# First raw-Bass version of the fused layernorm, 16-head causal attention and top-1 expert block, with hand-placed semaphores and rotating PSUM banks

A Trainium2 kernel in raw Bass, reviewed for correctness before it was run.

## The reference

~~~python
import numpy as np
import jax
import jax.numpy as jnp
def _softmax(x, axis=-1):
    return jax.nn.softmax(x, axis=axis)
def _gelu(x):
    return jax.nn.gelu(x, approximate=True)
def _silu(x):
    return jax.nn.silu(x)
def _sigmoid(x):
    return jax.nn.sigmoid(x)
def _layernorm(x, axis=-1, eps=1e-05):
    m = jnp.mean(x, axis=axis, keepdims=True)
    v = jnp.var(x, axis=axis, keepdims=True)
    return (x - m) / jnp.sqrt(v + eps)
def _scatter_add(tgt, idx, src, axis=0):
    return tgt.at[idx].add(src)
def _segment_sum(src, seg, n):
    return jax.ops.segment_sum(src, seg, n)
kernel_name = 'mk_prb_d1_jaxref_r4_1e84d6'
def setup_inputs(seed: int=0):
    np.random.seed(seed)
    _w = jnp.asarray
    def _L0_attn_setup():
        import jax, jax.numpy as jnp
        import numpy as np
        N_HEADS = 16
        HEAD_DIM = 64
        ROPE_THETA = 10000.0
        EPS = 1e-06
        def _rmsnorm(x, w):
            rms = jnp.sqrt(jnp.mean(jnp.square(x), axis=-1, keepdims=True) + EPS)
            return x / rms * w
        def _rope(x, cos, sin):
            x1, x2 = jnp.split(x, 2, axis=-1)
            return jnp.concatenate([x1 * cos - x2 * sin, x1 * sin + x2 * cos], axis=-1)
        key = jax.random.key(seed)
        ks = jax.random.split(key, 3)
        B, T, C = (2, 512, 256)
        x = jax.random.normal(ks[0], (B, T, C), dtype=jnp.float32)
        wqkv = jax.random.normal(ks[1], (3 * N_HEADS * HEAD_DIM, C), dtype=jnp.float32) * C ** (-0.5)
        wo = jax.random.normal(ks[2], (C, N_HEADS * HEAD_DIM), dtype=jnp.float32) * (N_HEADS * HEAD_DIM) ** (-0.5)
        q_norm_w = jnp.ones((HEAD_DIM,), dtype=jnp.float32)
        k_norm_w = jnp.ones((HEAD_DIM,), dtype=jnp.float32)
        return {'x': x, 'wqkv': wqkv, 'wo': wo, 'q_norm_w': q_norm_w, 'k_norm_w': k_norm_w}
    _L0_attn_in = _L0_attn_setup()
    def _L0_ffn_setup():
        import jax, jax.numpy as jnp
        import numpy as np
        B, S, H, E = (2, 2048, 256, 8)
        SCALE = 0.5
        key = jax.random.key(seed)
        k1, k2 = jax.random.split(key)
        x = jax.random.normal(k1, (B, S, H), dtype=jnp.float32)
        gate_w = jax.random.normal(k2, (E, H), dtype=jnp.float32) * 0.02
        coeff = SCALE * (1.0 + 0.05 * jnp.arange(E, dtype=jnp.float32))
        expert_w = coeff[:, None, None] * jnp.eye(H, dtype=jnp.float32)
        return {'x': x, 'gate_w': gate_w, 'expert_w': expert_w}
    _L0_ffn_in = _L0_ffn_setup()
    _d = {'L0_attn_x': _L0_attn_in['x'], 'L0_attn_wqkv': _L0_attn_in['wqkv'], 'L0_attn_wo': _L0_attn_in['wo'], 'L0_attn_q_norm_w': _L0_attn_in['q_norm_w'], 'L0_attn_k_norm_w': _L0_attn_in['k_norm_w'], 'L0_ffn_gate_w': _L0_ffn_in['gate_w'], 'L0_ffn_expert_w': _L0_ffn_in['expert_w']}
    _x0 = _d['L0_attn_x']
    _d['L0_attn_x'] = jax.random.normal(jax.random.fold_in(jax.random.key(seed), 1), (16, 512, 256), dtype=_x0.dtype)
    del _x0
    return _d
def reference(L0_attn_x, L0_attn_wqkv, L0_attn_wo, L0_attn_q_norm_w, L0_attn_k_norm_w, L0_ffn_gate_w, L0_ffn_expert_w):
    def _L0_attn_ref(x, wqkv, wo, q_norm_w, k_norm_w):
        import jax, jax.numpy as jnp
        import numpy as np
        N_HEADS = 16
        HEAD_DIM = 64
        ROPE_THETA = 10000.0
        EPS = 1e-06
        def _rmsnorm(x, w):
            rms = jnp.sqrt(jnp.mean(jnp.square(x), axis=-1, keepdims=True) + EPS)
            return x / rms * w
        def _rope(x, cos, sin):
            x1, x2 = jnp.split(x, 2, axis=-1)
            return jnp.concatenate([x1 * cos - x2 * sin, x1 * sin + x2 * cos], axis=-1)
        B, T, C = x.shape
        H, D = (N_HEADS, HEAD_DIM)
        qkv = jnp.einsum('btc,oc->bto', x, wqkv)
        q, k, v = jnp.split(qkv, 3, axis=-1)
        def to_heads(t):
            return t.reshape(B, T, H, D).transpose(0, 2, 1, 3)
        q, k, v = (to_heads(q), to_heads(k), to_heads(v))
        q = _rmsnorm(q, q_norm_w)
        k = _rmsnorm(k, k_norm_w)
        inv_freq = 1.0 / ROPE_THETA ** (jnp.arange(0, D, 2, dtype=jnp.float32) / D)
        freqs = jnp.arange(T, dtype=jnp.float32)[:, None] * inv_freq
        cos, sin = (jnp.cos(freqs), jnp.sin(freqs))
        q = _rope(q, cos, sin)
        k = _rope(k, cos, sin)
        scale = D ** (-0.5)
        attn = jnp.einsum('bhtd,bhsd->bhts', q, k) * scale
        causal = jnp.tril(jnp.ones((T, T), dtype=bool))
        attn = jnp.where(causal, attn, -jnp.inf)
        attn = jax.nn.softmax(attn.astype(jnp.float32), axis=-1).astype(q.dtype)
        out = jnp.einsum('bhts,bhsd->bhtd', attn, v)
        out = out.transpose(0, 2, 1, 3).reshape(B, T, H * D)
        return jnp.einsum('bte,ce->btc', out, wo)
    def _L0_ffn_ref(x, gate_w, expert_w):
        import jax, jax.numpy as jnp
        import numpy as np
        B, S, H, E = (2, 2048, 256, 8)
        SCALE = 0.5
        scores = jnp.einsum('bsh,eh->bse', x, gate_w)
        chosen = jnp.argmax(scores, axis=-1)
        onehot = jax.nn.one_hot(chosen, gate_w.shape[0], dtype=x.dtype)
        expert_out = jnp.einsum('bsh,efh->bsef', x, expert_w)
        return x + jnp.einsum('bsef,bse->bsf', expert_out, onehot)
    x = L0_attn_x
    xn = _layernorm(x, axis=-1)
    x = x + _L0_attn_ref(xn, L0_attn_wqkv, L0_attn_wo, L0_attn_q_norm_w, L0_attn_k_norm_w) + _L0_ffn_ref(xn, L0_ffn_gate_w, L0_ffn_expert_w)
    return x
_drawn_inputs = setup_inputs
def setup_inputs(seed=0):
    import zlib
    import numpy as np
    out = dict(_drawn_inputs(seed))
    spreads = {'L0_attn_q_norm_w': (1.0, 0.6), 'L0_attn_k_norm_w': (1.0, 0.6)}
    factors = {}
    for name, (base, spread) in spreads.items():
        noise = np.random.default_rng([zlib.crc32(name.encode()), seed]).standard_normal(out[name].shape)
        drawn = base * np.exp(spread * noise) if base else spread * noise
        out[name] = jnp.asarray(drawn.astype(out[name].dtype))
    for name, factor in factors.items():
        out[name] = (out[name] * factor).astype(out[name].dtype)
    return out
~~~

## The kernel

A first version; none has passed the check yet.

The kernel keeps all weights in SBUF as float32r high and low parts, and streams 16 batches through five engines. It works on one pair of heads at a time and overlaps the next pair's QKV, RoPE and RMS work with the current pair's softmax. Three shared PSUM banks rotate under `g_free` tokens, while scores, transposed probabilities and outputs have banks of their own. Each consumer counts its waits in `Seen` and subtracts them with `settle()`, so the same code serves unrolled and looped trips.

~~~python
from contextlib import ExitStack
from types import SimpleNamespace
import numpy as np
import concourse.bass as bass
from concourse import mybir
from concourse.alu_op_type import AluOpType as ALU
ACT = mybir.ActivationFunctionType
AX = mybir.AxisListType
F32 = mybir.dt.float32
F32R = mybir.dt.float32r
BF16 = mybir.dt.bfloat16
U32 = mybir.dt.uint32
P = 128
HEADS = 16
D = 64
PAIRS = HEADS // 2
SCALE = D ** -0.5
RMS_EPS = 1e-6
LN_EPS = 1e-5
MASKED = -1e30
TERMS = ((0, 0), (0, 1), (1, 0))
def banks(at_start, at_end):
    if at_start:
        return SimpleNamespace(qt=0, kt=1, ot=2, proj=(2, 0), exp=(1, 2), qkv=(0, 1, 2, 0))
    if at_end:
        return SimpleNamespace(qt=0, kt=1, ot=2, exp=(0, 1), xt=(2, 0), qkv=(0, 1, 2, 0), gate=1)
    return SimpleNamespace(qt=0, kt=1, ot=2, exp=(0, 1), qkv=(2, 0, 1, 2))
FIRST_BANKS = SimpleNamespace(xt=(2, 0), gate=0, qkv=(1, 2, 0, 1))
class Seen:
    def __init__(self, eng):
        self.eng, self.n = eng, {}
    def __call__(self, sem, by=1):
        self.n[sem] = self.n.get(sem, 0) + by
        return self.n[sem]
    def settle(self):
        for sem, n in self.n.items():
            self.eng.sem_inc(sem, -n)
        self.n = {}
def block_program(nc, x, wqkv_t, wo_t, norm_w, rope_cos, rope_sin, gate_t, expert_t, out):
    B, T, C = x.shape
    NT = T // P
    NC = C // P
    E = gate_t.shape[2]
    NI = 2 * NT
    PW = 2 * D
    assert PW == P and E == PAIRS and C == 2 * P and T == 512
    x_rows = x.rearrange("b (t p) c -> b p t c", p=P)
    out_rows = out.rearrange("b (t p) c -> b p t c", p=P)
    with ExitStack() as ctx:
        def sb(name, shape, dt=F32):
            return ctx.enter_context(nc.sbuf_tensor(name, shape, dt))
        def sem(name):
            return ctx.enter_context(nc.semaphore(name))
        w_qkv = sb("w_qkv", [P, 2, NC, PAIRS, 3 * PW], F32R)
        w_exp = sb("w_exp", [P, 2, NC, E, C], F32R)
        w_out = sb("w_out", [P, 2, PAIRS, C], F32R)
        w_gate = sb("w_gate", [P, 2, NC, E], F32R)
        t_cos = sb("t_cos", [P, NT, 2, D])
        t_sin = sb("t_sin", [P, NT, 2, D])
        nw = sb("nw", [P, 2, D])
        ident = sb("ident", [P, P])
        ident_b = sb("ident_b", [P, P], BF16)
        mask_b = sb("mask_b", [P, P], BF16)
        expert_no = sb("expert_no", [P, E])
        expert_no_i = sb("expert_no_i", [P, E], mybir.dt.int32)
        neg_half = sb("neg_half", [P, NI * 2])
        xin = sb("xin", [P, NT, C])
        xn = sb("xn", [P, NT, C])
        out_sb = xn
        res = sb("res", [P, NT, C])
        acc = sb("acc", [P, NT, C])
        xn_t = sb("xn_t", [P, 2, NC, T], F32R)
        o_t = sb("o_t", [P, 2, PAIRS, T], F32R)
        ln_stat = sb("ln_stat", [P, NT, 6])
        ln_mv = sb("ln_mv", [P, NT, 2])
        ln_ve = sb("ln_ve", [P, NT])
        ln_rstd = sb("ln_rstd", [P, NT])
        top = sb("top", [P, NT, 8])
        top_i = sb("top_i", [P, NT, 8], U32)
        chosen = sb("chosen", [P, NT])
        onehot = sb("onehot", [P, NT, E])
        scores_g = sb("scores_g", [P, NT, E])
        work = sb("work", [P, 5, NT * 2 * PW])
        qk = work[:, 0, :].rearrange("p (t n) -> p t n", t=NT)
        qk_cos = work[:, 1, :].rearrange("p (t n) -> p t n", t=NT)
        qk_sin = work[:, 2, :].rearrange("p (t n) -> p t n", t=NT)
        qk_sq = work[:, 3, :].rearrange("p (t n) -> p t n", t=NT)
        qk_rot = work[:, 4, :].rearrange("p (t n) -> p t n", t=NT)
        v = sb("v", [P, PAIRS, NT, PW])
        ss = sb("ss", [P, NT, 4])
        ms = sb("ms", [P, NT, 4])
        rms_inv = sb("rms_inv", [P, NT, 4])
        q_scale = sb("q_scale", [P, NT, 2])
        q_t = sb("q_t", [P, T])
        k_t = sb("k_t", [P, T])
        prob = sb("prob", [P, 2, T])
        prob_t = sb("prob_t", [P, 2, T])
        neg_max = sb("neg_max", [P, NT, 2])
        bias = sb("bias", [P, NT, 2])
        row_sum = sb("row_sum", [P, NT, 2])
        row_inv = sb("row_inv", [P, NT, 2])
        o_rows = prob[:, 0, :].rearrange("p (t n) -> p t n", t=NT)
        ps_g = [ctx.enter_context(nc.psum_tensor(f"ps_g{i}", [P, 512], F32)) for i in range(3)]
        ps_s = [ctx.enter_context(nc.psum_tensor(f"ps_s{i}", [P, 512], F32)) for i in range(2)]
        ps_p = [ctx.enter_context(nc.psum_tensor(f"ps_p{i}", [P, 512], F32)) for i in range(2)]
        ps_o = ctx.enter_context(nc.psum_tensor("ps_o", [P, 512], F32))
        s = SimpleNamespace(**{name: sem(name) for name in (
            "consts_sp const_pool const_self w_split w_split_act w_free "
            "x_loaded x_free x_var x_rstd xn_pe xn_pool res_done xt_act xt_dve xnt_act xnt_dve "
            "gate_dve onehot_self qkv_act qk_dve qk_cos_pool ss_pool rms_self qk_rot_self qk_rot_pe rms_dve "
            "qt_act kt_dve qt_pe kt_pe ot_act ot_dve exp_dve proj_dve out_ready out_stored out_last "
            "scores_dve bias_act prob_pe pt_act pt_dve prob_t_act prob_t_dve o_dve o_pe ot_hi_pe ot_lo_pe "
            "dve_self acc_self start_pe"
        ).split()})
        g_free = [sem(f"g_free{i}") for i in range(3)]
        block = ctx.enter_context(nc.Block())
        ITEMS = [(h, i) for i in (1, 3, 2, 0) for h in range(2)]
        BY_ACT = {m for m in range(NI) if m % 2 == 0}
        QKV_STEP = {1: 0, 2: 1, 3: 2, 4: 3}
        QKV_STEP_NEXT = {4: 0, 5: 1, 6: 2, 7: 3}
        XT_STEP, GATE_STEP = 1, 8
        def batches(eng, batch):
            batch(0, True, False)
            with eng.Fori(1, B - 1) as b:
                batch(b, False, False)
            batch(B - 1, False, True)
        def pairs(eng, pair):
            pair(0, PAIRS - 1, 1)
            with eng.Fori(1, PAIRS - 1) as hp:
                pair(hp, hp - 1, hp + 1)
            pair(PAIRS - 1, PAIRS - 2, 0)
        def is_int(hp, n):
            return isinstance(hp, int) and hp == n
        WCH = 2 * 3 * PW * 3
        def weight_chunks():
            yield w_gate[:, :, :, :].rearrange("p a c e -> p a (c e)"), gate_t.rearrange("p c e -> p (c e)")
            for c in range(NC):
                for hp in range(0, PAIRS, 4):
                    yield (w_qkv[:, :, c, hp:hp + 4, :].rearrange("p a h n -> p a (h n)"),
                           wqkv_t[:, c, hp:hp + 4, :].rearrange("p h n -> p (h n)"))
            for c in range(NC):
                yield (w_exp[:, :, c, :, :].rearrange("p a e n -> p a (e n)"),
                       expert_t[:, c, :, :].rearrange("p e n -> p (e n)"))
            yield (w_out[:, :, :, :].rearrange("p a h n -> p a (h n)"), wo_t.rearrange("p h n -> p (h n)"))
        @block.sync
        def _(sp):
            seen = Seen(sp)
            for dst, src in ((nw[:, :, :], norm_w), (xin[:, :, :], x_rows[0]), (t_cos[:, :, 0, :], rope_cos),
                             (t_sin[:, :, 0, :], rope_sin)):
                sp.dma_start(dst, src).then_inc(s.consts_sp, 16)
            flat = work[:, :, :].rearrange("p a n -> p (a n)")
            for n, (dst, src) in enumerate(weight_chunks()):
                if n >= 2:
                    sp.wait_ge(s.w_free, seen(s.w_free))
                size = src.free_size()
                sp.dma_start(flat[:, (n % 2) * WCH:(n % 2) * WCH + size], src).then_inc(s.w_split, 16)
            seen.settle()
            def batch(b, first, last):
                if not last:
                    sp.wait_ge(s.x_free, seen(s.x_free))
                    sp.dma_start(xin[:, :, :], x_rows[b + 1]).then_inc(s.x_loaded, 16)
                if not first:
                    sp.wait_ge(s.out_ready, seen(s.out_ready))
                    sp.dma_start(out_rows[b - 1], out_sb[:, :, :]).then_inc(s.out_stored, 16)
                seen.settle()
            batches(sp, batch)
            sp.wait_ge(s.out_ready, 1)
            sp.dma_start(out_rows[B - 1], out_sb[:, :, :]).then_inc(s.out_last, 16)
            sp.wait_ge(s.out_last, 16)
        @block.gpsimd
        def _(pool):
            seen = Seen(pool)
            pool.memset(ident[:, :], 0.0).then_inc(s.const_self, 1)
            pool.memset(ident_b[:, :], 0.0).then_inc(s.const_self, 1)
            pool.memset(mask_b[:, :], 0.0).then_inc(s.const_self, 1)
            pool.memset(neg_half[:, :], -0.5).then_inc(s.const_self, 1)
            pool.iota(expert_no_i[:, :], [[1, E]], base=0, channel_multiplier=0).then_inc(s.const_self, 1)
            pool.wait_ge(s.const_self, 5)
            for m in (ident, ident_b):
                pool.affine_select(out=m[:, :], in_=m[:, :], compare_op=ALU.not_equal, fill=1.0,
                                   base=0, pattern=[[-1, P]], channel_multiplier=1)
            pool.affine_select(out=mask_b[:, :], in_=mask_b[:, :], compare_op=ALU.is_ge, fill=MASKED,
                               base=0, pattern=[[-1, P]], channel_multiplier=1).then_inc(s.start_pe, 1)
            pool.tensor_copy(expert_no[:, :], expert_no_i[:, :]).then_inc(s.const_pool, 1)
            def layernorm():
                pool.wait_ge(s.x_var, seen(s.x_var))
                pool.tensor_tensor(ln_rstd[:, :], ln_ve[:, :], neg_half[:, 0:NT], ALU.pow).then_inc(s.x_rstd, 1)
                pool.wait_ge(s.xn_pool, seen(s.xn_pool))
                pool.tensor_tensor(res[:, :, :], xin[:, :, :], xn[:, :, :], ALU.add).then_inc(s.res_done, 1)
            def rotate(t):
                pool.wait_ge(s.qk_cos_pool, seen(s.qk_cos_pool))
                half = [y[:, t, :].rearrange("p (h two d) -> p h two d", two=2, d=D // 2)
                        for y in (qk_cos, qk_sin, qk_rot)]
                for a in range(2):
                    r = pool.tensor_tensor(half[2][:, :, a, :], half[0][:, :, a, :], half[1][:, :, 1 - a, :], ALU.add)
                return r
            def finish_qk(last_rot):
                last_rot.then_inc(s.qk_rot_self, 1)
                pool.wait_ge(s.ss_pool, seen(s.ss_pool))
                pool.tensor_tensor(rms_inv[:, :, :], ms[:, :, :],
                                   neg_half[:, :].rearrange("p (t n) -> p t n", t=NT), ALU.pow).then_inc(s.rms_self, 1)
                pool.wait_ge(s.rms_self, seen(s.rms_self))
                pool.wait_ge(s.qk_rot_self, seen(s.qk_rot_self))
                k_rot = qk_rot[:, :, PW:].rearrange("p t (h d) -> p t h d", d=D)
                pool.tensor_tensor(k_rot, k_rot, rms_inv[:, :, 2:4].unsqueeze(3).to_broadcast([P, NT, 2, D]), ALU.mult)\
                    .then_inc(s.qk_rot_pe, 1)
            def qkv_next():
                for t in range(NT):
                    r = rotate(t)
                finish_qk(r)
            layernorm()
            qkv_next()
            seen.settle()
            def batch(b, first, last):
                def pair(hp, hp_prev, hp_next):
                    at_end = is_int(hp, PAIRS - 1)
                    if at_end and not last:
                        layernorm()
                    if not (at_end and last):
                        qkv_next()
                    seen.settle()
                pairs(pool, pair)
            batches(pool, batch)
        @block.scalar
        def _(act):
            seen = Seen(act)
            def xt_hi(g):
                for c in range(NC):
                    act.wait_ge(s.xt_act, seen(s.xt_act))
                    act.activation(xn_t[:, 0, c, :], ps_g[g.xt[c]][:, :], ACT.Copy).then_inc(s.xnt_act, 1)
            def take_qkv(t, hp, g):
                ps = ps_g[g.qkv[t]]
                act.wait_ge(s.qkv_act, seen(s.qkv_act))
                act.activation(qk[:, t, :], ps[:, 0:2 * PW], ACT.Copy).then_inc(s.qk_dve, 1)
                act.activation(qk_sq[:, t, :], ps[:, 0:2 * PW], ACT.Square).then_inc(s.qk_dve, 1)
                act.activation(v[:, hp, t, :], ps[:, 2 * PW:3 * PW], ACT.Copy).then_inc(g_free[g.qkv[t]], 1)
            xt_hi(FIRST_BANKS)
            for t in range(NT):
                take_qkv(t, 0, FIRST_BANKS)
            seen.settle()
            def ot_hi(hp, g):
                act.wait_ge(s.ot_act, seen(s.ot_act))
                act.activation(o_t[:, 0, hp, :], ps_g[g.ot][:, :], ACT.Copy).then_inc(s.ot_dve, 1)
            def batch(b, first, last):
                def pair(hp, hp_prev, hp_next):
                    at_start, at_end = is_int(hp, 0), is_int(hp, PAIRS - 1)
                    g = banks(at_start, at_end)
                    act.wait_ge(s.qt_act, seen(s.qt_act))
                    act.activation(q_t[:, :], ps_g[g.qt][:, :], ACT.Copy).then_inc(g_free[g.qt], 1)
                    if not (at_start and first):
                        ot_hi(hp_prev, g)
                    steps = QKV_STEP_NEXT if at_end else QKV_STEP
                    for step in range(NI + 2):
                        if step < NI:
                            h, i = ITEMS[step]
                            act.wait_ge(s.bias_act, seen(s.bias_act))
                            act.activation(prob[:, step % 2, 0:(i + 1) * P], ps_s[step % 2][:, 0:(i + 1) * P], ACT.Exp,
                                           bias=bias[:, i, h:h + 1], scale=q_scale[:, i, h:h + 1],
                                           accum_out=row_sum[:, i, h:h + 1]).then_inc(s.prob_pe, 1)
                        if at_end and not last and step == XT_STEP:
                            xt_hi(g)
                        if step in steps and not (at_end and last):
                            take_qkv(steps[step], hp_next, g)
                        m = step - 1
                        if m in BY_ACT:
                            w = (ITEMS[m][1] + 1) * P
                            act.wait_ge(s.pt_act, seen(s.pt_act))
                            act.activation(prob_t[:, m % 2, 0:w], ps_p[m % 2][:, 0:w], ACT.Copy).then_inc(s.prob_t_act, 1)
                    seen.settle()
                pairs(act, pair)
            batches(act, batch)
            ot_hi(PAIRS - 1, banks(True, False))
        @block.tensor
        def _(pe):
            seen = Seen(pe)
            def product(ps, lhs, rhs, parts=NC):
                n = 0
                for c in range(parts):
                    for a, b in TERMS:
                        r = pe.matmul(ps, lhs(a, c), rhs(b, c), start=(n == 0), stop=(n == 3 * parts - 1))
                        n += 1
                return r
            def bank(i):
                pe.wait_ge(g_free[i], seen(g_free[i]))
                return ps_g[i]
            def xt(g):
                pe.wait_ge(s.xn_pe, seen(s.xn_pe))
                for c in range(NC):
                    ps = bank(g.xt[c])
                    for t in range(NT):
                        r = pe.transpose(ps[:, t * P:(t + 1) * P], xn[:, t, c * P:(c + 1) * P], ident[:, :])
                    r.then_inc(s.xt_act, 1)
            def gate(g):
                ps = bank(g.gate)
                for t in range(NT):
                    rows = slice(t * P, (t + 1) * P)
                    r = product(ps[:, t * E:(t + 1) * E], lambda a, c: xn_t[:, a, c, rows], lambda b, c: w_gate[:, b, c, :])
                r.then_inc(s.gate_dve, 1)
            def qkv(t, hp, g):
                rows = slice(t * P, (t + 1) * P)
                product(bank(g.qkv[t])[:, 0:3 * PW], lambda a, c: xn_t[:, a, c, rows], lambda b, c: w_qkv[:, b, c, hp, :])\
                    .then_inc(s.qkv_act, 1)
            def experts(hp, g):
                for half in range(2):
                    ps = bank(g.exp[half])
                    for t in (2 * half, 2 * half + 1):
                        rows = slice(t * P, (t + 1) * P)
                        r = product(ps[:, (t % 2) * C:(t % 2 + 1) * C], lambda a, c: xn_t[:, a, c, rows],
                                    lambda b, c: w_exp[:, b, c, hp, :])
                    r.then_inc(s.exp_dve, 1)
            def ot(g):
                pe.wait_ge(s.o_pe, seen(s.o_pe))
                ps = bank(g.ot)
                for t in range(NT):
                    r = pe.transpose(ps[:, t * P:(t + 1) * P], o_rows[:, t, :], ident[:, :])
                r.then_inc(s.ot_act, 1)
            def proj(g):
                for half in range(2):
                    ps = bank(g.proj[half])
                    for t in (2 * half, 2 * half + 1):
                        rows = slice(t * P, (t + 1) * P)
                        r = product(ps[:, (t % 2) * C:(t % 2 + 1) * C], lambda a, c: o_t[:, a, c, rows],
                                    lambda b, c: w_out[:, b, c, :], PAIRS)
                    r.then_inc(s.proj_dve, 1)
            for i in range(3):
                pe.sem_inc(g_free[i], 1)
            pe.wait_ge(s.start_pe, seen(s.start_pe))
            pe.wait_ge(s.w_split_act, seen(s.w_split_act))
            xt(FIRST_BANKS)
            gate(FIRST_BANKS)
            for t in range(NT):
                qkv(t, 0, FIRST_BANKS)
            seen.settle()
            def scores(m):
                h, i = ITEMS[m]
                rows, w = slice(h * D, (h + 1) * D), (i + 1) * P
                ps = ps_s[m % 2]
                pe.matmul(ps[:, 0:w], q_t[rows, i * P:w], k_t[rows, 0:w], start=True, stop=False)
                pe.matmul(ps[:, i * P:w], ident_b[:, :], mask_b[:, :], start=False, stop=True,
                          skip_group_check=True).then_inc(s.scores_dve, 1)
            def transpose_probs(m):
                h, i = ITEMS[m]
                pe.wait_ge(s.prob_pe, seen(s.prob_pe))
                for j in range(i + 1):
                    r = pe.transpose(ps_p[m % 2][:, j * P:(j + 1) * P], prob[:, m % 2, j * P:(j + 1) * P], ident[:, :])
                r.then_inc(s.pt_act if m in BY_ACT else s.pt_dve, 1)
            def values(m, hp):
                h, i = ITEMS[m]
                ready = s.prob_t_act if m in BY_ACT else s.prob_t_dve
                pe.wait_ge(ready, seen(ready))
                at = i * PW + h * D
                for j in range(i + 1):
                    r = pe.matmul(ps_o[:, at:at + D], prob_t[:, m % 2, j * P:(j + 1) * P],
                                  v[:, hp, j, h * D:(h + 1) * D], start=(j == 0), stop=(j == i))
                return r
            def batch(b, first, last):
                def pair(hp, hp_prev, hp_next):
                    at_start, at_end = is_int(hp, 0), is_int(hp, PAIRS - 1)
                    g = banks(at_start, at_end)
                    pe.wait_ge(s.qk_rot_pe, seen(s.qk_rot_pe))
                    for n, (i, done) in enumerate(((g.qt, s.qt_act), (g.kt, s.kt_dve))):
                        ps = bank(i)
                        for t in range(NT):
                            r = pe.transpose(ps[:, t * P:(t + 1) * P], qk_rot[:, t, n * PW:(n + 1) * PW], ident[:, :])
                        r.then_inc(done, 1)
                    if not (at_start and first):
                        ot(g)
                    if at_start and not first:
                        proj(g)
                    experts(hp, g)
                    steps = QKV_STEP_NEXT if at_end else QKV_STEP
                    for step in range(NI + 2):
                        if step < NI:
                            scores(step)
                        if at_end and not last:
                            if step == XT_STEP:
                                xt(g)
                        if step in steps and not (at_end and last):
                            qkv(steps[step], hp_next, g)
                        if at_end and not last and step == GATE_STEP:
                            gate(g)
                        if 1 <= step <= NI:
                            transpose_probs(step - 1)
                        if step >= 2:
                            r = values(step - 2, hp)
                    r.then_inc(s.o_dve, 1)
                    seen.settle()
                pairs(pe, pair)
            batches(pe, batch)
            ot(banks(True, False))
            proj(banks(True, False))
        @block.vector
        def _(dve):
            seen = Seen(dve)
            def own(r):
                r.then_inc(s.dve_self, 1)
                dve.wait_ge(s.dve_self, seen(s.dve_self))
            def split(hi, lo, src, signal):
                own(dve.tensor_copy(hi, src))
                dve.tensor_tensor(lo, src, hi.bitcast(F32), ALU.subtract).then_inc(signal, 1)
            def layernorm():
                for t in range(NT):
                    r = dve.bn_stats(ln_stat[:, t, :], xin[:, t, :])
                own(r)
                for t in range(NT):
                    r = dve.bn_aggr(ln_mv[:, t, :], ln_stat[:, t, :])
                own(r)
                dve.tensor_scalar(ln_ve[:, :], ln_mv[:, :, 1], LN_EPS, None, ALU.add).then_inc(s.x_var, 1)
                dve.wait_ge(s.x_rstd, seen(s.x_rstd))
                for t in range(NT):
                    r = dve.tensor_scalar(xn[:, t, :], xin[:, t, :], ln_mv[:, t, 0:1], ln_rstd[:, t:t + 1],
                                          ALU.subtract, ALU.mult)
                r.then_inc(s.xn_pe, 1)
                dve.drain().then_inc(s.xn_pool, 1)
            def xt_lo(g):
                for c in range(NC):
                    dve.wait_ge(s.xnt_act, seen(s.xnt_act))
                    dve.tensor_tensor(xn_t[:, 1, c, :], ps_g[g.xt[c]][:, :], xn_t[:, 0, c, :].bitcast(F32), ALU.subtract)\
                        .then_inc(g_free[g.xt[c]], 1)
            def choose(g):
                dve.wait_ge(s.gate_dve, seen(s.gate_dve))
                own(dve.tensor_copy(scores_g[:, :, :], ps_g[g.gate][:, 0:NT * E].rearrange("p (t e) -> p t e", t=NT)))
                for t in range(NT):
                    r = dve.max(top[:, t, :], scores_g[:, t, :])
                    if t == 0:
                        r.then_inc(g_free[g.gate], 1)
                own(r)
                for t in range(NT):
                    r = dve.max_index(top_i[:, t, :], top[:, t, :], scores_g[:, t, :])
                own(r)
                own(dve.tensor_copy(chosen[:, :], top_i[:, :, 0]))
                for t in range(NT):
                    r = dve.tensor_scalar(onehot[:, t, :], expert_no[:, :], chosen[:, t:t + 1], None, ALU.is_equal)
                own(r)
            def rope_products(t):
                dve.wait_ge(s.qk_dve, seen(s.qk_dve))
                src = qk[:, t, :].rearrange("p (n h d) -> p n h d", n=2, h=2)
                for dst, table in ((qk_cos, t_cos), (qk_sin, t_sin)):
                    r = dve.tensor_tensor(dst[:, t, :].rearrange("p (n h d) -> p n h d", n=2, h=2), src,
                                          table[:, t, :, :].unsqueeze(2).to_broadcast([P, 2, 2, D]), ALU.mult)
                r.then_inc(s.qk_cos_pool, 1)
                dve.wait_ge(s.qk_dve, seen(s.qk_dve))
                return dve.tensor_reduce(ss[:, t, :], qk_sq[:, t, :].rearrange("p (n d) -> p n d", d=D), AX.X, ALU.add)
            def mean_square(r):
                own(r)
                dve.tensor_scalar(ms[:, :, :], ss[:, :, :], 1.0 / D, RMS_EPS, ALU.mult, ALU.add).then_inc(s.ss_pool, 1)
            dve.wait_ge(s.consts_sp, 64)
            layernorm()
            dve.wait_ge(s.const_pool, 1)
            own(dve.tensor_copy(t_cos[:, :, 1, :], t_cos[:, :, 0, :]))
            own(dve.tensor_copy(t_sin[:, :, 1, :], t_sin[:, :, 0, :]))
            for t in range(NT):
                for table in (t_cos, t_sin):
                    dve.tensor_tensor(table[:, t, :, :], table[:, t, :, :], nw[:, :, :], ALU.mult)
            flat = work[:, :, :].rearrange("p a n -> p (a n)")
            for n, (dst, src) in enumerate(weight_chunks()):
                size = src.free_size()
                dve.wait_ge(s.w_split, seen(s.w_split, 16))
                split(dst[:, 0, :], dst[:, 1, :], flat[:, (n % 2) * WCH:(n % 2) * WCH + size], s.w_free)
            own(dve.memset(bias[:, :, :], 0.0))
            dve.memset(neg_max[:, :, :], 0.0).then_inc(s.w_split_act, 1)
            xt_lo(FIRST_BANKS)
            choose(FIRST_BANKS)
            for t in range(NT):
                r = rope_products(t)
            mean_square(r)
            seen.settle()
            def ot_lo(hp, g):
                dve.wait_ge(s.ot_dve, seen(s.ot_dve))
                dve.tensor_tensor(o_t[:, 1, hp, :], ps_g[g.ot][:, :], o_t[:, 0, hp, :].bitcast(F32), ALU.subtract)\
                    .then_inc(g_free[g.ot], 1)
            def output(g):
                for half in range(2):
                    dve.wait_ge(s.proj_dve, seen(s.proj_dve))
                    rows = slice(2 * half, 2 * half + 2)
                    dve.tensor_tensor(out_sb[:, rows, :], ps_g[g.proj[half]][:, :].rearrange("p (t c) -> p t c", c=C),
                                      acc[:, rows, :], ALU.add).then_inc(g_free[g.proj[half]], 1)
            def batch(b, first, last):
                def pair(hp, hp_prev, hp_next):
                    at_start, at_end = is_int(hp, 0), is_int(hp, PAIRS - 1)
                    g = banks(at_start, at_end)
                    if at_start:
                        dve.wait_ge(s.res_done, seen(s.res_done))
                    dve.wait_ge(s.kt_dve, seen(s.kt_dve))
                    r = dve.tensor_scalar(q_scale[:, :, :], rms_inv[:, :, 0:2], SCALE, None, ALU.mult)
                    if at_start and not last:
                        r.then_inc(s.x_free, 1)
                    dve.tensor_copy(k_t[:, :], ps_g[g.kt][:, :]).then_inc(g_free[g.kt], 1)
                    if not (at_start and first):
                        ot_lo(hp_prev, g)
                    if at_start and not first:
                        output(g)
                    for half in range(2):
                        dve.wait_ge(s.exp_dve, seen(s.exp_dve))
                        ps = ps_g[g.exp[half]]
                        for t in (2 * half, 2 * half + 1):
                            r = dve.scalar_tensor_tensor(acc[:, t, :], ps[:, (t % 2) * C:(t % 2 + 1) * C],
                                                         onehot[:, t, bass.ds(hp, 1)],
                                                         res[:, t, :] if at_start else acc[:, t, :],
                                                         ALU.mult, ALU.add)
                            if at_start and not first and t == 0:
                                r.then_inc(s.out_ready, 1)
                        r.then_inc(g_free[g.exp[half]], 1)
                    steps = QKV_STEP_NEXT if at_end else QKV_STEP
                    if at_end and not last:
                        dve.wait_ge(s.x_loaded, seen(s.x_loaded, 16))
                        if not first:
                            dve.wait_ge(s.out_stored, seen(s.out_stored, 16))
                        layernorm()
                    for step in range(NI + 2):
                        if step < NI:
                            h, i = ITEMS[step]
                            dve.wait_ge(s.scores_dve, seen(s.scores_dve))
                            own(dve.tensor_reduce(neg_max[:, i, h:h + 1], ps_s[step % 2][:, 0:(i + 1) * P],
                                                  AX.X, ALU.max, negate=True))
                            dve.tensor_tensor(bias[:, i, h:h + 1], neg_max[:, i, h:h + 1], q_scale[:, i, h:h + 1],
                                              ALU.mult).then_inc(s.bias_act, 1)
                        if at_end and not last and step == XT_STEP:
                            xt_lo(g)
                        m = step - 1
                        if 0 <= m < NI and m not in BY_ACT:
                            w = (ITEMS[m][1] + 1) * P
                            dve.wait_ge(s.pt_dve, seen(s.pt_dve))
                            dve.tensor_copy(prob_t[:, m % 2, 0:w], ps_p[m % 2][:, 0:w]).then_inc(s.prob_t_dve, 1)
                        if step in steps and not (at_end and last):
                            r = rope_products(steps[step])
                            if steps[step] == NT - 1:
                                mean_square(r)
                        if at_end and not last and step == GATE_STEP:
                            choose(g)
                    dve.wait_ge(s.o_dve, seen(s.o_dve))
                    own(dve.reciprocal(row_inv[:, :, :], row_sum[:, :, :]))
                    dve.tensor_tensor(o_rows[:, :, :].rearrange("p t (h d) -> p (t h) d", d=D),
                                      ps_o[:, :].rearrange("p (n d) -> p n d", d=D),
                                      row_inv[:, :, :].rearrange("p t h -> p (t h)").unsqueeze(2).to_broadcast([P, NI, D]),
                                      ALU.mult).then_inc(s.o_pe, 1)
                    seen.settle()
                pairs(dve, pair)
            batches(dve, batch)
            g = banks(True, False)
            ot_lo(PAIRS - 1, g)
            dve.wait_ge(s.out_stored, seen(s.out_stored, 16))
            output(g)
            dve.drain().then_inc(s.out_ready, 1)
def rope_tables(T, half):
    f = np.float32
    expo = (np.arange(0, 2 * half, 2, dtype=f) / f(2 * half)).astype(np.float64)
    inv = (1.0 / (10000.0 ** expo).astype(f).astype(np.float64)).astype(f)
    ang = (np.arange(T, dtype=f)[:, None] * inv).astype(np.float64)
    return np.cos(ang).astype(f), np.sin(ang).astype(f)
def kernel(**inputs):
    import concourse.bacc as bacc
    from concourse.bass_utils import run_bass_kernel_spmd
    x = np.ascontiguousarray(inputs["L0_attn_x"])
    B, T, C = x.shape
    nt, ncp = T // P, C // P
    wqkv = np.asarray(inputs["L0_attn_wqkv"])
    wqkv_t = wqkv.reshape(3, PAIRS, 2 * D, ncp, P).transpose(4, 3, 1, 0, 2).reshape(P, ncp, PAIRS, 6 * D)
    wo_t = np.asarray(inputs["L0_attn_wo"]).reshape(C, PAIRS, 2 * D).transpose(2, 1, 0)
    gate_w = np.asarray(inputs["L0_ffn_gate_w"])
    gate_t = gate_w.reshape(-1, ncp, P).transpose(2, 1, 0)
    expert_t = np.asarray(inputs["L0_ffn_expert_w"]).reshape(-1, C, ncp, P).transpose(3, 2, 0, 1)
    norm_w = np.stack([np.asarray(inputs["L0_attn_q_norm_w"]), np.asarray(inputs["L0_attn_k_norm_w"])])
    norm_w = np.broadcast_to(norm_w, (P, 2, D))
    cos, sin = rope_tables(T, D // 2)
    rope_cos = np.concatenate([cos, cos], 1).reshape(nt, P, D).transpose(1, 0, 2)
    rope_sin = np.concatenate([sin, -sin], 1).reshape(nt, P, D).transpose(1, 0, 2)
    arrays = {
        "x": x, "wqkv_t": wqkv_t, "wo_t": wo_t, "norm_w": norm_w, "rope_cos": rope_cos, "rope_sin": rope_sin,
        "gate_t": gate_t, "expert_t": expert_t,
    }
    arrays = {f"in_{k}": np.ascontiguousarray(a) for k, a in arrays.items()}
    nc = bacc.Bacc("TRN2", target_bir_lowering=False, num_devices=1)
    args = [nc.dram_tensor(k, a.shape, mybir.dt.from_np(a.dtype), kind="ExternalInput").ap() for k, a in arrays.items()]
    args.append(nc.dram_tensor("out", x.shape, F32, kind="ExternalOutput").ap())
    block_program(nc, *args)
    r = run_bass_kernel_spmd(nc, [arrays], core_ids=[0])
    return r.results[0]["out"]
~~~

## The check

The check is the build for the chip, then a run in the instruction-level simulator with its race detector on. The run must end, and the outputs must be finite and agree with the reference within bounds. The ways it can end:

A. it passes
B. a data race: two accesses to the same memory (SBUF, PSUM or DRAM) that nothing orders, a PSUM bank conflict among them
C. a semaphore race: a wait that different increments can meet, or an increment or clear that is not ordered with a wait and can change what the wait sees
D. deadlock or hang: instructions wait on each other for ever, whether the build finds the cycle, the simulator stops, or the run times out
E. NaN or inf turns up in an output or on the way
F. wrong values: finite, but they differ from the reference by more than the check allows
G. a read of memory that was never written or still holds another tile's data, or an access out of bounds
H. the build refuses the kernel: no space, an operand or instruction that the hardware rules do not allow, or a check of the builder such as low-precision accumulation
I. the chip stops the program with an error

## The review, before the run

**Space.** SBUF adds up to about 206.8 KiB per partition: 96 KiB of weights, 32 for `o_t`, 20 for `work`, 16 for `v`, and the rest. That is just under the roughly 208 KiB usable. PSUM is 3+2+2+1 = 8 banks. There are 55 semaphores.

**Token counts, safe.**
- Every `bank(i)` has exactly one release, and `settle()` subtracts only what was waited for.
- `x_loaded` has 15 loads and 15 waits. `out_stored` has 15 stores and 14+1 waits. `res_done` is 16 against 16.
- Walking the last pair step by step (`xt` at step 1, qkv at steps 4–7, gate at step 8) shows no cycle.

**Reuse, safe.**
- `out_sb = xn`: `output` runs after the `res_done` wait, and the next layernorm waits for `out_stored`.
- `o_rows` aliases `prob[:, 0]`: DVE writes it after `o_dve`, and ACT's next exp follows `ot_hi`, which waits for `ot_act`.
- `ps_s`, `ps_p`, `prob_t` and `ps_o` are each protected by PE's in-order waits on `prob_pe`, `prob_t_*` and `o_pe`.
- `qk`, `qk_cos`, `qk_rot` and `rms_inv` are closed through `qk_rot_pe`.
- DVE read-after-write pairs go through `own`.

**Numerics, safe.** The RoPE signs, norm weights folded into the tables, the query scale inside Exp, the causal mask by matmul, and the three-term split all match the reference. PSUM groups in one `ps_g` bank, and those in `ps_o`, are finished one after another.

**q_t, the least trusted place.** No semaphore tells PE directly that `q_t` is ready. ACT's copy signals only a bank token: `act.activation(q_t[:, :], ps_g[g.qt][:, :], ACT.Copy).then_inc(g_free[g.qt], 1)`, with `qt=0`. PE is ordered behind it if it takes bank 0 again before `scores(0)`.

- In middle and last pairs, `exp=(0, 1)`, so `experts` takes bank 0 and then bank 1. Both `q_t` and `k_t` are covered.
- In pair 0 of later batches, `proj=(2, 0)` takes bank 0. This is covered.
- In pair 0 of batch 0, `if at_start and not first: proj(g)` is skipped, `ot` is skipped too, and `exp=(1, 2)`.

In that last case PE waits for bank 0 before the q transposes, bank 1 before the k transposes, then bank 1 again (DVE's `k_t` copy) and bank 2. Bank 2 was released by ACT's first-phase `take_qkv(1)`, well before the `q_t` copy.

`scores(0)` then reads `q_t[0:64, 128:256]`, and `scores(1)` reads `q_t` as well. Bank 0 is next taken by `qkv(0)` in step 1, after both reads. DVE's chain does not pass through ACT's copy either: it waits only for `res_done` and `kt_dve`. So the write and the first reads of `q_t` are unordered. The expert matmuls probably make the timing harmless, so values may look right, but a happens-before detector should report it.

**w_split, second suspicion.** SP issues chunks 0 and 1 back to back, both with `.then_inc(s.w_split, 16)`, and DVE waits for 16, 32, and so on. The Trainium skill's DMA page says two in-flight DMAs sharing a semaphore can fill each other's count. If the detector does not treat transfers on one queue as finishing in order, this is a semaphore race and would be seen earlier than `q_t`. The other DMA semaphores either wait for the full total (`consts_sp`, 64) or have one transfer in flight.

**Remaining risks.** Builder acceptance of negative `sem_inc`, Pool `pow` and the mixed fp32/bf16 accumulation group cannot be confirmed from the text. An argmax near-tie is unlikely to matter.

A 3%, B 50%, C 30%, D 3%, E 1%, F 3%, G 2%, H 7%, I 1%

Forecast: B

## The result

The version failed with a semaphore race.

~~~text
SemaphoreRace: DVE (I-3076) waits for semaphore $103 w_split >= 16, which can be met by SP (I-56) (incremented it to 16) and also by SP (I-57) (incremented it to 32): on hardware the wait may pass after either.
~~~

## The repair

A later version passed the same check. Against the failing version:

~~~diff
--- before.py
+++ after.py
@@ -19,8 +19,8 @@
 LN_EPS = 1e-5
 MASKED = -1e30
 TERMS = ((0, 0), (0, 1), (1, 0))
-def banks(at_start, at_end):
-    if at_start:
+def banks(with_proj, at_end):
+    if with_proj:
         return SimpleNamespace(qt=0, kt=1, ot=2, proj=(2, 0), exp=(1, 2), qkv=(0, 1, 2, 0))
     if at_end:
         return SimpleNamespace(qt=0, kt=1, ot=2, exp=(0, 1), xt=(2, 0), qkv=(0, 1, 2, 0), gate=1)
@@ -105,13 +105,14 @@
         ps_p = [ctx.enter_context(nc.psum_tensor(f"ps_p{i}", [P, 512], F32)) for i in range(2)]
         ps_o = ctx.enter_context(nc.psum_tensor("ps_o", [P, 512], F32))
         s = SimpleNamespace(**{name: sem(name) for name in (
-            "consts_sp const_pool const_self w_split w_split_act w_free "
+            "consts_sp const_pool const_self w_loaded0 w_loaded1 w_split_act w_free "
             "x_loaded x_free x_var x_rstd xn_pe xn_pool res_done xt_act xt_dve xnt_act xnt_dve "
             "gate_dve onehot_self qkv_act qk_dve qk_cos_pool ss_pool rms_self qk_rot_self qk_rot_pe rms_dve "
             "qt_act kt_dve qt_pe kt_pe ot_act ot_dve exp_dve proj_dve out_ready out_stored out_last "
             "scores_dve bias_act prob_pe pt_act pt_dve prob_t_act prob_t_dve o_dve o_pe ot_hi_pe ot_lo_pe "
             "dve_self acc_self start_pe"
         ).split()})
+        w_loaded = (s.w_loaded0, s.w_loaded1)
         g_free = [sem(f"g_free{i}") for i in range(3)]
         block = ctx.enter_context(nc.Block())
         ITEMS = [(h, i) for i in (1, 3, 2, 0) for h in range(2)]
@@ -153,7 +154,8 @@
                 if n >= 2:
                     sp.wait_ge(s.w_free, seen(s.w_free))
                 size = src.free_size()
-                sp.dma_start(flat[:, (n % 2) * WCH:(n % 2) * WCH + size], src).then_inc(s.w_split, 16)
+                sp.dma_start(flat[:, (n % 2) * WCH:(n % 2) * WCH + size], src)\
+                    .then_inc(w_loaded[n % 2], 16)
             seen.settle()
             def batch(b, first, last):
                 if not last:
@@ -244,7 +246,7 @@
             def batch(b, first, last):
                 def pair(hp, hp_prev, hp_next):
                     at_start, at_end = is_int(hp, 0), is_int(hp, PAIRS - 1)
-                    g = banks(at_start, at_end)
+                    g = banks(at_start and not first, at_end)
                     act.wait_ge(s.qt_act, seen(s.qt_act))
                     act.activation(q_t[:, :], ps_g[g.qt][:, :], ACT.Copy).then_inc(g_free[g.qt], 1)
                     if not (at_start and first):
@@ -335,7 +337,7 @@
                 h, i = ITEMS[m]
                 rows, w = slice(h * D, (h + 1) * D), (i + 1) * P
                 ps = ps_s[m % 2]
-                pe.matmul(ps[:, 0:w], q_t[rows, i * P:w], k_t[rows, 0:w], start=True, stop=False)
+                pe.matmul(ps[:, 0:w], q_t[rows, i * P:w], k_t[rows, 0:w], start=True, stop=True)
                 pe.matmul(ps[:, i * P:w], ident_b[:, :], mask_b[:, :], start=False, stop=True,
                           skip_group_check=True).then_inc(s.scores_dve, 1)
             def transpose_probs(m):
@@ -356,7 +358,7 @@
             def batch(b, first, last):
                 def pair(hp, hp_prev, hp_next):
                     at_start, at_end = is_int(hp, 0), is_int(hp, PAIRS - 1)
-                    g = banks(at_start, at_end)
+                    g = banks(at_start and not first, at_end)
                     pe.wait_ge(s.qk_rot_pe, seen(s.qk_rot_pe))
                     for n, (i, done) in enumerate(((g.qt, s.qt_act), (g.kt, s.kt_dve))):
                         ps = bank(i)
@@ -455,7 +457,7 @@
             flat = work[:, :, :].rearrange("p a n -> p (a n)")
             for n, (dst, src) in enumerate(weight_chunks()):
                 size = src.free_size()
-                dve.wait_ge(s.w_split, seen(s.w_split, 16))
+                dve.wait_ge(w_loaded[n % 2], seen(w_loaded[n % 2], 16))
                 split(dst[:, 0, :], dst[:, 1, :], flat[:, (n % 2) * WCH:(n % 2) * WCH + size], s.w_free)
             own(dve.memset(bias[:, :, :], 0.0))
             dve.memset(neg_max[:, :, :], 0.0).then_inc(s.w_split_act, 1)
@@ -478,7 +480,7 @@
             def batch(b, first, last):
                 def pair(hp, hp_prev, hp_next):
                     at_start, at_end = is_int(hp, 0), is_int(hp, PAIRS - 1)
-                    g = banks(at_start, at_end)
+                    g = banks(at_start and not first, at_end)
                     if at_start:
                         dve.wait_ge(s.res_done, seen(s.res_done))
                     dve.wait_ge(s.kt_dve, seen(s.kt_dve))
@@ -490,6 +492,7 @@
                         ot_lo(hp_prev, g)
                     if at_start and not first:
                         output(g)
+                        own(dve.drain())
                     for half in range(2):
                         dve.wait_ge(s.exp_dve, seen(s.exp_dve))
                         ps = ps_g[g.exp[half]]
~~~

## Which parts matter

Each of these was run through the same check:

- only the part of the repair at lines 22 to 23 (from `def banks(at_start, at_end):`) of the failing version: failed with a semaphore race, as before
- only the part of the repair at lines 338 to 338 (from `pe.matmul(ps[:, 0:w], q_t[rows, i * P:w], k_t[rows, 0:w], start=True, `) of the failing version: failed with a semaphore race, as before
- only the part of the repair at lines 481 to 493 (from `g = banks(at_start, at_end)`) of the failing version: failed with a semaphore race, as before
- the repair without its part at lines 22 to 23 (from `def banks(at_start, at_end):`) of the failing version: passed the check
- the repair without its part at lines 481 to 493 (from `g = banks(at_start, at_end)`) of the failing version: failed with a data race ("PsumBankConflict: PSUM bank conflict (core 0): DVE READ(ps_g1) and the earlier PE WRITE(ps_g1) both use PSUM bank 1, partitions 0-31, and nothing orders them: the earlier instruction is PE instruction #79 and engine DVE is only synchronized with PE instructions through #76. Two engines may not access one 2048-byte PSUM bank within the same 32-partition quadrant at the same time, reads included and whether or not their bytes overlap (here partitions 0-127 on PE and 0-127 on DVE): the bank is one single-ported RAM per partition and the hardware does not ar")

## Why

**The fault.** In the sync program, the weight loop issues its transfers with one shared semaphore:

`sp.dma_start(flat[:, (n % 2) * WCH:(n % 2) * WCH + size], src).then_inc(s.w_split, 16)`

The guard before it, `if n >= 2: sp.wait_ge(s.w_free, ...)`, skips the first two trips. SP therefore issues chunk 0 (the gate weights) and chunk 1 (the first QKV piece) with nothing between them. Each adds 16 to `w_split`.

On DVE, the first trip of the matching loop executes `dve.wait_ge(s.w_split, seen(s.w_split, 16))`, a wait for 16. The two transfers can bring the count to 16 and then 32. Nothing says that chunk 0 must supply the 16 that DVE sees.

That is the tool's message: `w_split >= 16` can be met by I-56, which took it to 16, and by I-57, which took it to 32. Counting the loop, these are the first two transfers on that semaphore, chunks 0 and 1.

The later trips have the same shape. `w_free` for chunk 0 lets SP issue chunk 2 while chunk 1 may still be in flight, and DVE then waits for 32. The data slots are double-buffered by `n % 2`, but the semaphore is not.

**What removes it.** Three edits act together: the names `w_loaded0` and `w_loaded1`, the increment on `w_loaded[n % 2]`, and the wait on `w_loaded[n % 2]`.

Each semaphore now has at most one transfer in flight. Chunk n+2 reuses the semaphore of chunk n, and SP issues it only after the `w_free` increment from the `split` of chunk n. That `split` follows DVE's wait for chunk n in DVE's program order. This cures the fault, because every wait on these two semaphores now has exactly one transfer that can satisfy it.

No run isolates these edits. Three runs that each lacked them failed with a semaphore race as before, and no other lines of the repair touch `w_split`.

**The other edits.** The parameter rename in `banks` is neutral: the repair without it passed. It is passed by position.

The change to `banks(at_start and not first, at_end)` on ACT, PE and DVE does not touch this semaphore. Read from the code, it does close an ordering gap. In the first pair of the first batch, `exp` becomes `(0, 1)` in place of `(1, 2)`, so `experts` takes bank 0. PE thereby waits for ACT's `q_t` copy before the first scores matmul. Whether the checker would have reported `q_t` once `w_split` was repaired was not run.

The repair without the DVE part failed with a bank conflict on `ps_g1`, but that run does not show the `q_t` gap. It left PE and ACT on `exp=(0, 1)` while DVE kept `(1, 2)` for that pair. DVE would then read bank 1 after the first `exp_dve`, while PE goes on to fill bank 1 for the second half. The bank map must change on all three engines together. The failing version had them in agreement.

**Not settled.** `own(dve.drain())` shares its part with the DVE bank change, so no run tests it alone. It stands between `output`'s reads of `acc` and the expert loop's first write of `acc`.

The change from `stop=False` to `stop=True` in `scores` did not help by itself, and the repair was not run without it.

## On a chip

It could do harm on a chip; no chip run was made. The Trainium skill's page on DMA bandwidth and descriptors says each of up to 16 engines adds its own part of the 16, and that a second transfer's early completions can fill the count of the first; it reports stale partitions observed on trn2. Here DVE could split stale bytes of `work` into the weight tables, with no error raised.

## The review in hindsight

The review named the cause but chose another letter. Its second suspicion describes the two chunks issued back to back on `w_split` and says that this "would be seen earlier than `q_t`".

The step that went wrong is the condition in front of it: "If the detector does not treat transfers on one queue as finishing in order". The review left that open and gave C 30% against B's 50%. The DMA page it had just cited answers the question for the chip, though not for the detector: completion is not FIFO per issuing engine, and one queue does not order two transfers. With that, the race in the load loop is real on a chip whatever a detector assumes. Since it precedes all the pair work, it is the first failure.

The `q_t` trace agrees with the code, and the repair changes exactly that bank map. No run shows whether the checker would have reported it.

The safe lines on reuse did not cover `acc`, which `output` reads and the expert loop then overwrites. The repair adds a drain there; no run tests that drain alone.

## What to carry to other kernels

When a load loop is double-buffered, count the transfers in flight per semaphore as well as per data slot. Two transfers in flight on one semaphore make a wait for less than their full total ambiguous, even from one queue; give each slot its own semaphore and issue the next transfer on it only after its wait has been passed and the slot's data has been read. When a bank map is shared by several engines, change it on all of them at once: the run that left one engine on the old map ended in a bank conflict. When two hazards are found, ask which one executes first before choosing how the kernel fails.
